# A change to a kernel

A Trainium2 kernel in Tile for eight cores. Each change is traced through the code before it is run; then its result is given, and at the end why.

## The inputs

From the reference program:

~~~python
kernel_name = 'mk_recurrent_d1_jaxref_r4_f56dfe'
_drawn_inputs = setup_float32
def setup_float32(seed: int=0):
    np.random.seed(seed)
    _w = jnp.asarray
    def _L0_attn_setup():
        import jax, jax.numpy as jnp
        import numpy as np
        HEADS = 16
        key = jax.random.key(0)
        ks = jax.random.split(key, 5)
        B, T, D = (2, 512, 512)
        s = 0.02
        return {'x': jax.random.normal(ks[0], (B, T, D), dtype=jnp.float32), 'Wq': jax.random.normal(ks[1], (D, D), dtype=jnp.float32) * s, 'Wk': jax.random.normal(ks[2], (D, D), dtype=jnp.float32) * s, 'Wv': jax.random.normal(ks[3], (D, D), dtype=jnp.float32) * s, 'Wo': jax.random.normal(ks[4], (D, D), dtype=jnp.float32) * s}
    _L0_attn_in = _L0_attn_setup()
    def _L0_ffn_setup():
        import jax, jax.numpy as jnp
        import numpy as np
        LN_EPS = 1e-05
        Q_EPS = 1e-05
        def ternary_quantize(w):
            scale = jnp.mean(jnp.abs(w))
            return jnp.clip(jnp.round(w / (scale + Q_EPS)), -1.0, 1.0)
        def layernorm(x, gamma, beta):
            mu = jnp.mean(x, axis=-1, keepdims=True)
            var = jnp.mean(jnp.square(x - mu), axis=-1, keepdims=True)
            return (x - mu) * jax.lax.rsqrt(var + LN_EPS) * gamma + beta
        key = jax.random.key(0)
        k_x, k_w = jax.random.split(key)
        B, S, D_IN, D_OUT = (4, 512, 512, 512)
        x = jax.random.normal(k_x, (B, S, D_IN), dtype=jnp.float32)
        std = np.sqrt(2.0 / D_OUT).astype(np.float32)
        weight = jax.random.normal(k_w, (D_OUT, D_IN), dtype=jnp.float32) * std
        bias = jnp.zeros((D_OUT,), dtype=jnp.float32)
        ln_gamma = jnp.ones((D_IN,), dtype=jnp.float32)
        ln_beta = jnp.zeros((D_IN,), dtype=jnp.float32)
        return {'x': x, 'weight': weight, 'bias': bias, 'ln_gamma': ln_gamma, 'ln_beta': ln_beta}
    _L0_ffn_in = _L0_ffn_setup()
    _d = {'L0_attn_x': _L0_attn_in['x'], 'L0_attn_Wq': _L0_attn_in['Wq'], 'L0_attn_Wk': _L0_attn_in['Wk'], 'L0_attn_Wv': _L0_attn_in['Wv'], 'L0_attn_Wo': _L0_attn_in['Wo'], 'L0_ffn_weight': _L0_ffn_in['weight'], 'L0_ffn_bias': _L0_ffn_in['bias'], 'L0_ffn_ln_gamma': _L0_ffn_in['ln_gamma'], 'L0_ffn_ln_beta': _L0_ffn_in['ln_beta']}
    _x0 = _d['L0_attn_x']
    _d['L0_attn_x'] = jax.random.normal(jax.random.fold_in(jax.random.key(0), 1), (2, 2048, 512), dtype=_x0.dtype)
    del _x0
    return _d
def setup_float32(seed=0):
    import zlib
    import numpy as np
    out = dict(_drawn_inputs(seed))
    spreads = {'L0_ffn_bias': (0.0, 0.8), 'L0_ffn_ln_gamma': (1.0, 0.6), 'L0_ffn_ln_beta': (0.0, 0.8)}
    factors = {'L0_attn_Wq': 8.0, 'L0_attn_Wk': 8.0}
    for name, (base, spread) in spreads.items():
        noise = np.random.default_rng([zlib.crc32(name.encode()), seed]).standard_normal(out[name].shape)
        drawn = base * np.exp(spread * noise) if base else spread * noise
        out[name] = jnp.asarray(drawn.astype(out[name].dtype))
    for name, factor in factors.items():
        out[name] = (out[name] * factor).astype(out[name].dtype)
    return out
def setup_inputs():
    return {k: jnp.asarray(v).astype(jnp.bfloat16) for k, v in setup_float32(0).items()}
~~~

## The kernel

This version passes the check below.

~~~python
from concourse import bass, mybir
from concourse.replica_groups import get_cc_xor_peer_info
ACT = mybir.ActivationFunctionType
OP = mybir.AluOpType
BF = mybir.dt.bfloat16
F32 = mybir.dt.float32
ENG = mybir.EngineType
N_CORES = 8
GROUPS = [list(range(N_CORES))]
T = 2048
D = 512
P = 128
NT = T // P
DH = 32
VW = 4 * DH
SCALE = 1.0 / (T ** 0.5)
EPS = 1e-5
CHUNKS = [(0, 256), (256, 512), (768, 512), (1280, 512), (1792, 256)]
OWN_TILES = [[0, 4], [1], [2], [3]]
W = 256
NS = T // W
def input_shard_spec():
    eight = ("core_a", "core_b", "hbm")
    return {
        "L0_attn_x": ("core_a", None, None),
        "L0_attn_Wq": (None, eight),
        "L0_attn_Wk": (None, eight),
        "L0_attn_Wv": (None, eight),
    }
def kernel(tc, ins, outs):
    nc = tc.nc
    x, out = ins["L0_attn_x"], outs[0]
    pid = nc.sync.partition_id()
    grp = nc.sync.snap(pid % 4)
    with (
        tc.sbuf_pool(name="const", bufs=1) as cst,
        tc.sbuf_pool(name="data", bufs=1) as dat,
        tc.sbuf_pool(name="work", bufs=2) as wrk,
        tc.sbuf_pool(name="probs", bufs=12) as prb,
        tc.sbuf_pool(name="hold", bufs=7) as hld,
        tc.psum_pool(name="ps_s", bufs=3) as ps_s,
        tc.psum_pool(name="ps_a", bufs=1) as ps_a,
        tc.psum_pool(name="ps_m", bufs=1) as ps_m,
    ):
        def bank(shape, dt, name):
            return ps_m.tile(shape, dt, name=name, tag="bank")
        def evac(on_act, dst, src):
            if on_act:
                nc.scalar.copy(dst, src)
            else:
                nc.vector.tensor_copy(dst, src)
        def own_of(i):
            k = next(k for k, m in enumerate(OWN_TILES) if i in m)
            r0 = sum(CHUNKS[m][1] // 4 for m in OWN_TILES[k] if m < i)
            return k, r0, CHUNKS[i][1] // 4
        xown = [dat.tile([P, D], BF, name=f"xown{k}") for k in range(4)]
        ends = x[:, :, :].rearrange("o (q r) d -> (o q) r d", r=256)[0:8:7, bass.ds(grp * 64, 64), :]
        nc.sync.dma_start(out=xown[0][:], in_=ends)
        for i in (1, 2, 3):
            t0, w = CHUNKS[i]
            src = x[0:1, t0:t0 + w, :][:, bass.ds(grp * P, P), :].rearrange("o p d -> (o p) d")
            nc.sync.dma_start(out=xown[i][:], in_=src)
        wsb = {}
        for name in ("Wk", "Wq", "Wv"):
            w = cst.tile([P, 4, 64], BF, name=f"w_{name}")
            nc.scalar.dma_start(out=w[:], in_=ins[f"L0_attn_{name}"][:, :].rearrange("(k p) c -> p k c", p=P))
            wsb[name] = w
        fw = cst.tile([P, 4, D], BF, name="fw")
        nc.sync.dma_start(out=fw[:], in_=ins["L0_ffn_weight"][:, :].rearrange("(k p) c -> p k c", p=P))
        wo = cst.tile([P, 4, D], BF, name="wo")
        gb = cst.tile([8, P], BF, name="gb")
        brow = cst.tile([1, D], BF, name="brow")
        def late_loads():
            nc.sync.dma_start(out=gb[0:4, :], in_=ins["L0_ffn_ln_gamma"][:].rearrange("(k p) -> k p", p=P))
            nc.sync.dma_start(out=gb[4:8, :], in_=ins["L0_ffn_ln_beta"][:].rearrange("(k p) -> k p", p=P))
            nc.sync.dma_start(out=brow[:], in_=ins["L0_ffn_bias"][:].rearrange("(o d) -> o d", o=1))
            nc.sync.dma_start(out=wo[:], in_=ins["L0_attn_Wo"][:, :].rearrange("(k p) c -> p k c", p=P))
        half = cst.tile([P, 4], F32, name="half")
        nc.gpsimd.memset(half[:], -0.5)
        idn = cst.tile([P, P], BF, name="idn")
        nc.gpsimd.memset(idn[:], 1.0)
        nc.gpsimd.affine_select(out=idn[:], in_=idn[:], pattern=[[-1, P]], base=0, channel_multiplier=1,
                                compare_op=OP.is_equal, fill=0.0)
        ones = cst.tile([1, P], BF, name="ones")
        nc.vector.memset(ones[:], 1.0)
        warm = cst.tile([1, 1], F32, name="warm")
        nc.scalar.activation(warm[:], half[0:1, 0:1], ACT.Exp)
        V = cst.tile([P, NT, VW], BF, name="V")
        fil = cst.tile([P, D], BF, name="fil")
        nc.vector.memset(fil[:], 0.0)
        ones_f = cst.tile([P, P], F32, name="ones_f")
        after = cst.tile([P, NT], BF, name="after")
        one = cst.tile([P, DH], BF, name="one")
        zero = cst.tile([P, D], BF, name="zero")
        vsum = cst.tile([P, NT], F32, name="vsum")
        def late_constants():
            nc.gpsimd.memset(ones_f[:], 1.0)
            nc.gpsimd.memset(one[:], 1.0)
            nc.gpsimd.memset(vsum[:], 0.0)
            nc.gpsimd.iota(after[:], pattern=[[-1, NT]], base=NT - 1, channel_multiplier=0,
                           allow_small_or_imprecise_dtypes=True)
        def spin(n):
            ps = bank([P, D], F32, "spin")
            for _ in range(n):
                nc.tensor.matmul(ps[:], lhsT=fil[:, 0:P], rhs=fil[:], start=True, stop=True)
        stt = [cst.tile([P, 6], F32, name=f"st{k}") for k in range(4)]
        mv = [cst.tile([P, 2], F32, name=f"mv{k}") for k in range(4)]
        rs = [cst.tile([P, 1], F32, name=f"rs{k}") for k in range(4)]
        xn = [dat.tile([P, D], BF, name=f"xn{k}") for k in range(4)]
        xoT = [dat.tile([P, 4, P], BF, name=f"xoT{k}") for k in range(4)]
        def stats(k):
            nc.vector.bn_stats(stt[k][:], xown[k][:])
            nc.vector.bn_aggr(mv[k][:], stt[k][:])
            nc.vector.tensor_scalar_add(rs[k][:], mv[k][:, 1:2], EPS)
            nc.gpsimd.tensor_tensor(rs[k][:], rs[k][:], half[:, 0:1], op=OP.pow)
        def norm(k):
            nc.vector.tensor_scalar(xn[k][:], xown[k][:], mv[k][:, 0:1], rs[k][:, 0:1], OP.subtract, OP.mult)
        def tr_own(k):
            tp = bank([P, 4, P], BF, "tp")
            for d in range(4):
                nc.tensor.transpose(tp[:, d, :], xn[k][:, d * P:(d + 1) * P], idn[:])
            yield 0.3
            evac(k < 2, xoT[k][:], tp[:])
        def send(dst, src, **pattern):
            cc, sems = link
            sem = sems.pop(0)
            inc = cc.remote_dma_broadcast_einops(dst, src, remote_sem=sem, **pattern)
            cc.wait_inc(sem, inc, acquire=[dst])
        def gather(got, rows):
            cc, sems = link
            sem = sems.pop(0)
            for arm in tc.SwitchCoreId([ENG.Pool], n=128):
                rank = arm.logical % N_CORES
                to = [get_cc_xor_peer_info(arm.logical ^ rank ^ r, r, node_id_4=arm.node_id_4) for r in range(N_CORES)]
                if rank:
                    cc.remote_dma(got[rows, rank, :], got[rows, 0, :], remote_sem=sem, pid=to[rank].peer_pid,
                                  routing_id=to[rank].peer_routing_id, dma_engine_mask=to[rank].peer_dma_mask)
                else:
                    total = sum(bin(to[r].peer_dma_mask).count("1") for r in range(1, N_CORES))
                    cc.wait_inc(sem, total, acquire=[got[rows, :, :]])
        xg = [dat.tile([P, N_CORES, 4, w // 4], BF, name=f"xg{i}") for i, (t0, w) in enumerate(CHUNKS)]
        def share(i):
            k, r0, n = own_of(i)
            send(xg[i][:], xoT[k][:, :, r0:r0 + n], repeat="R p k f -> S p R k f")
        qT, kT = {}, {}
        def place(c):
            i = next(i for i, (t0, w) in enumerate(CHUNKS) if t0 <= c * W < t0 + w)
            n = CHUNKS[i][1] // 4
            return i, (c * W - CHUNKS[i][0]) // n, W // n
        def proj_kq(c, name, ps=None, on_act=False):
            i, g0, ng = place(c)
            if ps is None:
                ps = bank([P, W], F32, "proj")[:]
            pz = ps.rearrange("p (g f) -> p g f", g=ng)
            for k in range(4):
                for b in range(2):
                    nc.tensor.matmul(pz[64 * b:64 * b + 64, :, :], lhsT=wsb[name][:, k, :],
                                     rhs=xg[i][:, 4 * b + g0:4 * b + g0 + ng, k, :], start=k == 0, stop=k == 3,
                                     tile_position=(0, 64 * b), skip_group_check=True)
                yield W * 0.00055
            to = kT if name == "Wk" else qT
            to[c] = dat.tile([P, W], BF, name=f"{name}{c}")
            evac(on_act, to[c][:], ps)
        def proj_v(j):
            i, g0, ng = place(j // 2)
            per = ng // 2
            n = P // per
            ps = bank([P, 2, 64], F32, "vps")
            for b in range(2):
                for k in range(4):
                    for u in range(per):
                        g = g0 + (j % 2) * per + u
                        nc.tensor.matmul(ps[u * n:(u + 1) * n, b, :], lhsT=xg[i][:, 4 * b + g, k, :],
                                         rhs=wsb["Wv"][:, k, :], start=k == 0, stop=k == 3,
                                         tile_position=(0, u * n), skip_group_check=True)
                yield 0.16
            nc.vector.tensor_scalar_mul(V[:, j, :], ps[:].rearrange("p b e -> p (b e)"), 0.5)
        mine = [dat.tile([64, 2, w], BF, name=f"mine{i}") for i, (t0, w) in enumerate(CHUNKS)]
        acc, probs, held = {}, {}, {}
        def make_bins(c):
            full = [(j, 0, W) for j in range(2 * c)]
            bins = [[(2 * c, 0, W), (2 * c + 1, P, W - P)]]
            return bins + [full[k:k + 2] for k in range(0, len(full), 2)]
        BINS = [make_bins(c) for c in range(NS)]
        def scores(c, q):
            t0 = c * W
            b = BINS[c][q]
            sc = [ps_s.tile([P, 2, 512], F32, name="sc") for h in range(2)]
            at = 0
            for (j, off, n) in b:
                for g in range(4):
                    r = slice(32 * g, 32 * g + 32)
                    nc.tensor.matmul(sc[g % 2][:, g // 2, at:at + n], lhsT=kT[j // 2][r, j % 2 * P:(j % 2 + 1) * P],
                                     rhs=qT[c][r, off:off + n], start=True, stop=True,
                                     tile_position=(32 * g, 0))
                at += n
            for h in range(2):
                pt = prb.tile([P, 2, 512], BF, name="pt")
                nc.scalar.activation(pt[:, :, 0:at], sc[h][:, :, 0:at], ACT.Exp, scale=SCALE)
                at2 = 0
                for (j, off, n) in b:
                    if j * P >= t0:
                        d = pt[:, :, at2:at2 + P]
                        nc.gpsimd.affine_select(out=d, in_=d, pattern=[[0, 2], [1, P]], base=0,
                                                channel_multiplier=-1, compare_op=OP.is_ge, fill=1.0)
                    at2 += n
                probs[c, q, h] = pt
        def values(c, q):
            b = BINS[c][q]
            last = q == len(BINS[c]) - 1
            if q == 0:
                acc[c] = ps_a.tile([P, 2, W], F32, name="acc")
            ps = acc[c]
            if q == 0:
                for g in range(4):
                    nc.tensor.matmul(ps[32 * g:32 * g + 32, 1, :], lhsT=one[:],
                                     rhs=after[:, 2 * c:2 * c + 2].unsqueeze(2).broadcast_to([P, 2, P]),
                                     start=True, stop=False, tile_position=(0, 32 * g), skip_group_check=True)
            pts = [probs.pop((c, q, h)) for h in range(2)]
            at = 0
            for z, (j, off, n) in enumerate(b):
                for part in range(2):
                    for g in range(4):
                        nc.tensor.matmul(ps[32 * g:32 * g + 32, part, off:off + n],
                                         lhsT=one[:] if part else V[:, j, g * DH:(g + 1) * DH],
                                         rhs=pts[g % 2][:, g // 2, at:at + n], start=False,
                                         stop=last and z == len(b) - 1,
                                         tile_position=(0, 32 * g), skip_group_check=True)
                at += n
            if last:
                if c == NS - 1:
                    finished("sums", *(f"s{e}" for e in range(NS - 1)))
                    for a in range(2):
                        invert(c, acc[c], a)
                        normalise(c, acc[c], a)
                    swap(c)
                else:
                    held[c] = hld.tile([P, 2, W], F32, name="held")
                    nc.vector.tensor_copy(held[c][:], acc.pop(c)[:])
        recvs = [dat.tile([P, N_CORES, w // 4], BF, name=f"recv{i}") for i, (t0, w) in enumerate(CHUNKS)]
        gots = [dat.tile([P, N_CORES, D], BF, name=f"got{k}") for k in range(4)]
        rec = {}
        def invert(c, src, a):
            if a == 0:
                rec[c] = wrk.tile([P, W], F32, name="rec")
            t = slice(a * P, (a + 1) * P)
            nc.vector.reciprocal(rec[c][:, t], src[:, 1, t])
        def normalise(c, src, a):
            i = place(c)[0]
            at = c * W - CHUNKS[i][0] + a * P
            j = 2 * c + a
            for b in range(2):
                r = slice(64 * b, 64 * b + 64)
                nc.vector.scalar_tensor_tensor(mine[i][:, b, at:at + P], src[r, 0, a * P:(a + 1) * P], vsum[r, j:j + 1],
                                         rec[c][r, a * P:(a + 1) * P], op0=OP.add, op1=OP.mult)
        def swap(c):
            i = place(c)[0]
            t0, w = CHUNKS[i]
            if (c + 1) * W == t0 + w:
                send(recvs[i][0:64, :, :], mine[i][:].rearrange("p b (g f) -> p (b g) f", f=w // 4), rearrange="R p S f -> S p R f")
        def release(c):
            finished("sums")
            h = held.pop(c)
            for a in range(2):
                invert(c, h, a)
                yield
            i = place(c)[0]
            at = c * W - CHUNKS[i][0]
            o = h[:, 0, :].rearrange("p (a t) -> p a t", t=P)
            nc.gpsimd.tensor_tensor(o, o, vsum[:, 2 * c:2 * c + 2].unsqueeze(2).broadcast_to([P, 2, P]), OP.add)
            for b in range(2):
                r = slice(64 * b, 64 * b + 64)
                nc.gpsimd.tensor_tensor(mine[i][:, b, at:at + W], h[r, 0, :], rec[c][r, :], OP.mult)
            swap(c)
        def tile_sums():
            ps = bank([P, NT], F32, "vs")
            for m in range(NT - 1, 0, -1):
                for g in range(4):
                    nc.tensor.matmul(ps[32 * g:32 * g + 32, 0:m], lhsT=V[:, m, g * DH:(g + 1) * DH], rhs=one[:, 0:m],
                                     start=m == NT - 1, stop=m == 1, tile_position=(0, 32 * g), skip_group_check=True)
            yield 1.0
            nc.vector.tensor_copy(vsum[:, 0:NT - 1], ps[:, 0:NT - 1])
        wqT = cst.tile([P, 4, D], BF, name="wqT")
        wgT = cst.tile([P, 4, D], BF, name="wgT")
        gbT = cst.tile([P, 8], F32, name="gbT")
        betaB = cst.tile([P, 4, P], BF, name="betaB")
        bias2 = cst.tile([P, D], F32, name="bias2")
        wqn = cst.tile([P, 4, D], BF, name="wqn")
        tot = cst.tile([P, 1], F32, name="tot")
        cc2 = cst.tile([P, 4], F32, name="cc2")
        fwf = fw[:].rearrange("p k c -> p (k c)")
        def weight_sum():
            nc.scalar.activation(wqn[:].rearrange("p k c -> p (k c)"), fwf, ACT.Abs, accum_out=tot[:])
        thr = cst.tile([P, 2], F32, name="thr")
        def threshold():
            ps = bank([P, 1], F32, "totp")
            nc.tensor.matmul(ps[:], lhsT=ones_f[:], rhs=tot[:], start=True, stop=True)
            c = 0.5 / (D * D)
            nc.vector.tensor_scalar(thr[:, 0:1], ps[:], c, 0.5 * EPS, OP.mult, OP.add)
            nc.vector.tensor_scalar(thr[:, 1:2], ps[:], -c, -0.5 * EPS, OP.mult, OP.add)
            yield
        def quantize(k):
            finished("thr")
            lo = wrk.tile([P, D], BF, name="lo")
            nc.vector.tensor_scalar(lo[:], fw[:, k, :], thr[:, 1:2], None, OP.is_lt)
            nc.vector.scalar_tensor_tensor(wqn[:, k, :], fw[:, k, :], thr[:, 0:1], lo[:], op0=OP.is_gt, op1=OP.subtract)
            yield
        def gate_terms():
            tg = bank([P, 8], BF, "tg")
            nc.tensor.transpose(tg[:], gb[:], idn[0:8, 0:8])
            yield
            nc.vector.tensor_copy(gbT[:], tg[:])
        def gate_scales():
            finished("gt")
            nc.vector.tensor_copy(betaB[:], gbT[:, 4:8].unsqueeze(2).broadcast_to([P, 4, P]))
            den = cst.tile([P, 4], F32, name="den2")
            for k in range(4):
                nc.vector.tensor_scalar(den[:, k:k + 1], mv[k][:, 1:2], 1.0 + EPS, EPS * EPS, OP.mult, OP.add)
            nc.vector.reciprocal(den[:], den[:])
            for k in range(4):
                nc.vector.scalar_tensor_tensor(cc2[:, k:k + 1], mv[k][:, 1:2], EPS, den[:, k:k + 1],
                                               op0=OP.add, op1=OP.mult)
            root = cst.tile([P, 4], F32, name="root")
            nc.gpsimd.memset(root[:], 0.5)
            nc.gpsimd.tensor_tensor(cc2[:], cc2[:], root[:], op=OP.pow)
            yield
        def quant_tr(k):
            finished(f"qz{k}", "gt")
            tp = bank([P, D], BF, "tp")
            for a in range(4):
                nc.tensor.transpose(tp[:, a * P:(a + 1) * P], wqn[:, a, k * P:(k + 1) * P], idn[:])
            yield 0.3
            nc.vector.tensor_copy(wqT[:, k, :], tp[:])
            nc.vector.tensor_scalar(wgT[:, k, :], wqT[:, k, :], gbT[:, k:k + 1], None, OP.mult)
        def gate_bias(z):
            finished("gs", *(f"qt{k}" for k in range(4)))
            cols = slice(z * 256, (z + 1) * 256)
            ps = bank([P, 256], F32, "bps")
            nc.tensor.matmul(ps[:], lhsT=ones[:], rhs=brow[:, cols], start=True, stop=False)
            for k in range(4):
                nc.tensor.matmul(ps[:], lhsT=betaB[:, k, :], rhs=wqT[:, k, cols], start=False, stop=k == 3)
            yield 0.5
            nc.vector.tensor_copy(bias2[:, cols], ps[:])
        gate = [cst.tile([P, D], F32, name=f"gate{k}") for k in range(4)]
        hs = {}
        def make_gate(a, z):
            finished(f"gb{z}")
            cols = slice(z * 256, (z + 1) * 256)
            ps = bank([P, 256], F32, "hps")
            for k in range(4):
                nc.tensor.matmul(ps[:], lhsT=xoT[a][:, k, :], rhs=wgT[:, k, cols], start=k == 0, stop=k == 3)
            yield 0.5
            if z == 0:
                hs[a] = wrk.tile([P, D], F32, name="h")
            nc.vector.scalar_tensor_tensor(hs[a][:, cols], ps[:], cc2[:, a:a + 1], bias2[:, cols], op0=OP.mult, op1=OP.add)
            if z:
                th = wrk.tile([P, D], F32, name="th")
                nc.scalar.activation(th[:], hs[a][:], ACT.Tanh, scale=0.5)
                def last():
                    nc.vector.scalar_tensor_tensor(gate[a][:], th[:], 1.0, hs[a][:], op0=OP.add, op1=OP.mult)
                    yield
                side(state["now"] + 2, f"gate{a}", last)
        def deliver(i, z):
            t0, w = CHUNKS[i]
            own, r0, n = own_of(i)
            rows = slice(r0, r0 + n)
            cols = slice(z * 256, (z + 1) * 256)
            recv, got = recvs[i], gots[own]
            finished(f"g{own}1", f"gate{own}", *(f"s{c}" for c in range((t0 + w) // W) if c < NS - 1))
            if z == 0:
                nc.vector.tensor_copy(recv[64:P, 0::2, :], recv[0:64, 1::2, :])
            ps = bank([P, 256], F32, "ops")
            for k in range(4):
                nc.tensor.matmul(ps[rows, :], lhsT=recv[:, 2 * k, :], rhs=wo[:, k, cols], start=k == 0, stop=k == 3,
                                 tile_position=(0, r0), skip_group_check=True)
            yield 0.5
            sg = wrk.tile([P, 256], F32, name="sg")
            nc.vector.tensor_tensor(sg[rows, :], ps[rows, :], gate[own][rows, cols], OP.mult)
            nc.vector.tensor_tensor(got[rows, 0, cols], sg[rows, :], xown[own][rows, cols], OP.add)
            if z == 0:
                return
            gather(got, rows)
            for b in range(2):
                dst = out[b, t0:t0 + w, :].rearrange("(g i) d -> i g d", g=4)
                nc.sync.dma_start(out=dst, in_=got[rows, 4 * b:4 * b + 4, :])
        order = [(c, q) for c in range(NS) for q in range(len(BINS[c]))]
        tasks, sides, done, state = [], [], set(), {"now": 0, "cur": None}
        def task(at, name, f, *a):
            tasks.append((name, at, f, a))
        def side(at, name, f, *a):
            sides.append((name, at, f, a))
        def piece():
            t = next((t for t in tasks if t[1] <= state["now"]), None)
            if t:
                tasks.remove(t)
                for _ in t[2](*t[3]):
                    pass
                done.add(t[0])
        def side_piece():
            if state["cur"] is None:
                t = next((t for t in sides if t[1] <= state["now"]), None)
                if t is None:
                    return
                sides.remove(t)
                state["cur"] = t[0], t[2](*t[3])
            name, gen = state["cur"]
            try:
                next(gen)
            except StopIteration:
                done.add(name)
                state["cur"] = None
        def finished(*names):
            for n in names:
                if n in done:
                    continue
                t = next((t for t in tasks if t[0] == n), None)
                if t:
                    tasks.remove(t)
                    for _ in t[2](*t[3]):
                        pass
                    done.add(n)
                    continue
                if state["cur"]:
                    for _ in state["cur"][1]:
                        pass
                    done.add(state["cur"][0])
                    state["cur"] = None
                    if n in done:
                        continue
                t = next(t for t in sides if t[0] == n)
                sides.remove(t)
                for _ in t[2](*t[3]):
                    pass
                done.add(n)
        def run(*gens):
            for g in gens:
                for _ in g:
                    pass
        for j in range(4):
            task(0, f"v{j}", proj_v, j)
        for n in ("Wk", "Wq"):
            task(1, f"{n}2", proj_kq, 2, n)
        for j in (4, 5):
            task(1, f"v{j}", proj_v, j)
        for c in (3, 4):
            for n in ("Wk", "Wq"):
                task(3, f"{n}{c}", proj_kq, c, n)
        for j in (6, 7, 8, 9):
            task(4, f"v{j}", proj_v, j)
        task(5, "thr", threshold)
        for k in range(4):
            side(6, f"qz{k}", quantize, k)
        for c in (5, 6):
            for n in ("Wk", "Wq"):
                task(6, f"{n}{c}", proj_kq, c, n)
        for j in range(10, 16):
            task(7, f"v{j}", proj_v, j)
        task(8, "sums", tile_sums)
        task(8, "gt", gate_terms)
        side(11, "gs", gate_scales)
        for c, z in enumerate((9, 9, 9, 12, 17, 23, 30)):
            side(z, f"s{c}", release, c)
        for k in range(4):
            task(11, f"qt{k}", quant_tr, k)
        for z in range(2):
            task(12, f"gb{z}", gate_bias, z)
        for n in ("Wk", "Wq"):
            task(13, f"{n}7", proj_kq, 7, n)
        for i in range(4):
            for z in range(2):
                task((13, 14, 17, 19)[i], f"g{i}{z}", make_gate, i, z)
            for z in range(2):
                task((16, 18, 23, 34)[i], f"d{i}{z}", deliver, i, z)
        queue = []
        def attend():
            c, q = queue.pop(0)
            for j in {j for j, _, _ in BINS[c][q]}:
                finished(f"v{j}")
            values(c, q)
        link = [None, None]
        shared = [t[:] for t in (*xg, *recvs, *gots)]
        with (
            tc.manual_schedule(engines={ENG.PE, ENG.DVE, ENG.Activation, ENG.Pool}),
            tc.collective(replica_groups=GROUPS, shared_outs=shared, sems=15) as cc,
        ):
            link[:] = cc, list(cc.sems)
            late_constants()
            spin(14)
            stats(0)
            stats(1)
            norm(0)
            run(tr_own(0))
            share(0)
            norm(1)
            run(tr_own(1))
            share(1)
            spin(7)
            stats(2)
            stats(3)
            norm(2)
            norm(3)
            run(proj_kq(0, "Wk", ps_s.tile([P, 2, 512], F32, name="sc")[:, 0, 0:W], True),
                proj_kq(0, "Wq", ps_a.tile([P, 2, W], F32, name="acc")[:, 0, :]), tr_own(2))
            share(2)
            late_loads()
            for z, (c, q) in enumerate(order):
                state["now"] = z
                if z == 3:
                    nc.vector.memset(zero[:], 0.0)
                    for g in gots:
                        nc.sync.dma_start(out=g[:, 1:N_CORES, :], in_=zero[:].unsqueeze(1).broadcast_to([P, N_CORES - 1, D]))
                if z == 9:
                    for g in gots:
                        nc.vector.memset(g[:, 1, 0:1], 0.0)
                if q == 0 and c > 1:
                    finished(f"Wk{c}")
                    finished(f"Wq{c}")
                scores(c, q)
                queue.append((c, q))
                if z == 0:
                    weight_sum()
                    run(proj_kq(1, "Wk", ps_s.tile([P, 2, 512], F32, name="sc")[:, 0, 0:W]),
                        proj_kq(1, "Wq", ps_a.tile([P, 2, W], F32, name="acc")[:, 0, :]), tr_own(3))
                    share(3)
                    share(4)
                    continue
                piece()
                side_piece()
                if len(queue) > 2:
                    attend()
                piece()
            while queue:
                piece()
                side_piece()
                attend()
            finished(*(t[0] for t in tasks + sides))
            run(deliver(4, 0), deliver(4, 1))
~~~

## The check

Each version is built for the chip and then run in the instruction-level simulator with its race detector on. The run must end, and the outputs must be finite and agree with the reference within bounds. A version can fail by a data race, a semaphore race, a deadlock, NaN or inf, wrong values, a read of memory that it has not written, or a refusal by the build. The simulator fills memory that was never written with NaN and refuses most reads of bytes that still belong to an earlier tile. Tile gives a tile its slot at its first write; tiles of one tag take their slots in the order in which the code first writes them, while other ready work may be reordered; a deadlock over slots is found when the kernel is built.

## Change 1, to the kernel above

~~~diff
--- before.py
+++ after.py
@@ -239,7 +239,7 @@
                     nc.vector.tensor_copy(held[c][:], acc.pop(c)[:])
         recvs = [dat.tile([P, N_CORES, w // 4], BF, name=f"recv{i}") for i, (t0, w) in enumerate(CHUNKS)]
         gots = [dat.tile([P, N_CORES, D], BF, name=f"got{k}") for k in range(4)]
-        rec = {}
+        rec, sent = {}, {}
         def invert(c, src, a):
             if a == 0:
                 rec[c] = wrk.tile([P, W], F32, name="rec")
@@ -257,6 +257,7 @@
             i = place(c)[0]
             t0, w = CHUNKS[i]
             if (c + 1) * W == t0 + w:
+                sent[i] = state["now"]
                 send(recvs[i][0:64, :, :], mine[i][:].rearrange("p b (g f) -> p (b g) f", f=w // 4), rearrange="R p S f -> S p R f")
         def release(c):
             finished("sums")
@@ -386,11 +387,11 @@
         order = [(c, q) for c in range(NS) for q in range(len(BINS[c]))]
         tasks, sides, done, state = [], [], set(), {"now": 0, "cur": None}
         def task(at, name, f, *a):
-            tasks.append((name, at, f, a))
+            tasks.append((name, at if callable(at) else lambda: at, f, a))
         def side(at, name, f, *a):
             sides.append((name, at, f, a))
         def piece():
-            t = next((t for t in tasks if t[1] <= state["now"]), None)
+            t = next((t for t in tasks if t[1]() <= state["now"]), None)
             if t:
                 tasks.remove(t)
                 for _ in t[2](*t[3]):
@@ -466,11 +467,14 @@
             task(12, f"gb{z}", gate_bias, z)
         for n in ("Wk", "Wq"):
             task(13, f"{n}7", proj_kq, 7, n)
+        def arrived(i):
+            return lambda: sent[i] + 5 if i in sent and f"gate{own_of(i)[0]}" in done else len(order)
+        for i in range(4):
+            for z in range(2):
+                task(arrived(i), f"d{i}{z}", deliver, i, z)
         for i in range(4):
             for z in range(2):
                 task((13, 14, 17, 19)[i], f"g{i}{z}", make_gate, i, z)
-            for z in range(2):
-                task((16, 18, 23, 34)[i], f"d{i}{z}", deliver, i, z)
         queue = []
         def attend():
             c, q = queue.pop(0)
~~~

### Trace

1. The hunks in order.
   - `rec, sent = {}, {}` adds a Python dict.
   - `swap` records `sent[i] = state["now"]` before its send.
   - `task` wraps a number in a lambda, and `piece` calls `t[1]()`.
   - The `d{i}{z}` tasks get the time `arrived(i)` and now stand ahead of all `g{i}{z}` tasks. Issue order changes for the PE, DVE, Activation and Pool, and so does use of tags `bank`, `h`, `th`, `sg`, `rec`. No shape changes.

2. Do the Python closures bind correctly? `lambda: at` ends at the comma and `at` is a parameter of `task`; `arrived(i)` binds its own `i`. `side_piece` still compares integers for `sides`, and `finished` reads only `t[0]`, `t[2]`, `t[3]`. An unsent chunk returns `len(order)` = 36 while `now` stops at 35, so it does not fire. This closes.

3. Do the semaphores still suffice? There are 5 shares, 5 swaps and 5 gathers, which pop 15 of `sems=15`. Every core runs the same Python order, so the pops match.

4. Could a peer's gather land before the zero fill of `gots`? The memset at z == 9 touches each `g` after the fill, on DVE. Every release issues its DVE `invert` later, `mine` depends on `rec`, and a peer's `deliver` reads `recv` filled by that send. The chain is intact.

5. What did the old `deliver` also do? It calls `finished(f"g{own}1", f"gate{own}", ...)`, which forces the side `gate{own}`. The old list was g00, g01, d00, d01, g10, ... so gate0 was issued before g20. The new `arrived` waits until the gate is already done, so it forces nothing inside the loop. Does some other line issue gate0 before the third `h` tile is written? `wrk` has `bufs=2`. The schedule decides.

6. Hand run, with two pieces and one side step per z from z = 1.
   - z=1,2: v0..v3. z=3: Wk2 and Wq2 forced, then v4, v5. z=4,5: Wk3, Wq3, Wk4, Wq4.
   - z=6: v6, side qz0 (forces thr), v7. z=7: v8, v9. z=8,9: Wk5, Wq5, Wk6, Wq6. z=10 to 12: v10..v15.
   - z=13: sums, gt. z=14,15: qt0..qt3. z=16: gb0, gb1. z=17: Wk7, Wq7.
   - Each `quantize` takes two side steps: qz0 6-7, qz1 8-9, qz2 10-11, qz3 12-13. gs takes 14-15.
   - s0 has two yields, so it takes 16, 17, 18, and `sent[0]` = 18.

7. Continue.
   - z=18: the first piece is g00, then the side ends s0, then g01. g01 writes the rest of `hs[0]`, issues the tanh and appends gate0 with time 20 at the end of `sides`.
   - z=19: `arrived(0)` is 36 because gate0 is not done. Pieces are g10 and g11, which write `hs[1]` and append gate1 with time 21. The side step starts s1.
   - z=20: the first piece skips all d tasks and takes g20 (time 17). `finished("gb0")` returns at once. g20 makes a third tile, `hs[a] = wrk.tile([P, D], F32, name="h")`, and its `scalar_tensor_tensor` writes it on DVE.

8. Could gate0 already be issued by then? Its time is 20, and `side_piece` at z=20 comes after the first piece. `state["cur"]` is s1 anyway, and s2, s3 and s4 precede gate0 in the list. `attend` forces only `v{j}`, and the calls at q == 0 force only `Wk`/`Wq`. So `last()`, which reads `hs[0][:]` and `th`, is issued on DVE after the g20 write.

9. Follow the slots. Tag `h` has two slots, held by `hs[0]` and `hs[1]`. Both still have a later DVE reader in `nc.vector.scalar_tensor_tensor(gate[a][:], th[:], 1.0, hs[a][:], ...)`. The first write of `hs[2]` must wait for the release of `hs[0]`, which depends on that reader. Both instructions are on DVE, and `tc.manual_schedule(engines={... ENG.DVE ...})` names that engine as scheduled by hand in the code's order. The Trainium skill's PSUM page states that the VectorE queue is strict FIFO, so the reader cannot overtake the waiting write. The cycle closes inside one queue.

10. `th` has the same shape: g21 would need a third `th` while the first two await gate0 and gate1. `recv` is safe, as d{i}0 still precedes d{i}1, and `sg` is safe, as each deliver issues its read on DVE right after its write. `bank` tiles are allocated after each task's `finished` calls, so nesting does not interleave them.

11. Weighing: closures, semaphore count and zero-fill ordering hold. The slot cycle over `h` at g20 is certain from the printed order and would be met when the kernel is built, before any value exists. The forecast is a deadlock. The small doubt is whether the hand schedule could let gate0 ahead of g20.

Verdict before the run: it deadlocks (chance of passing: 5 in 100).

### Result

The version deadlocked.

~~~text
concourse.bass_interp.DeadlockException: Deadlock detected!
Tile h_1552 (needed by I-1553, InstTensorScalarPtr from kernel.py::356) is waiting for a slot of tag 'h' (without tag= or offset=, a tile's tag is its name) of pool 'work' (bufs=2); all of that tag's slots are held by h_1455, h_1505.
Tile hps_1571 (needed by I-1572, InstMatmult from kernel.py::352) is waiting for a slot of tag 'bank' of pool 'ps_m' (bufs=1); all of that tag's slots are held by hps_1547.
If the tiles on a line above must be live at the same time, raise bufs= for their tag or give some of them another tag.
Core 0, ins I-1554, InstReciprocal from kernel.py::247 deadlocked waiting for instruction I-1553, InstTensorScalarPtr from kernel.py::356 to start in instruction I-1554
Core 0, ins I-1573, InstMatmult from kernel.py::352 deadlocked waiting for instruction I-1572, InstMatmult from kernel.py::352 to start in instruction I-1573
Core 0, ins I-1574, InstMatmult from kernel.py::352 deadlocked waiting for instruction I-1573, InstMatmult from kernel.py::352 to start in instruction I-1574
Core 0, ins I-1576, InstTensorScalarPtr from kernel.py::356 deadlocked waiting for instruction I-1575, InstMatmult from kernel.py::352 to complete in instruction I-1576
Core 0, ins I-1576, InstTensorScalarPtr from kernel.py::356 deadlocked waiting for instruction I-1554, InstReciprocal from kernel.py::247 to start in instruction I-1576
Core 0, ins I-1578, InstActivation from kernel.py::359 deadlocked waiting for instruction I-1553, InstTensorScalarPtr from kernel.py::356 to complete in instruction I-1578
Core 0, ins I-1578, InstActivation from kernel.py::359 deadlocked waiting for instruction I-1576, InstTensorScalarPtr from kernel.py::356 to complete in instruction I-1578
Core 0, ins I-1581, InstMatmult from kernel.py::193 deadlocked waiting for instruction I-1575, InstMatmult from kernel.py::352 to start in instruction I-1581
Core 0, ins I-1582, InstMatmult from kernel.py::193 deadlocked wait
~~~

## Trying a fix

Steps 7 to 9 found it: h_1552 is `hs[2]` of g20, and h_1455 and h_1505 are `hs[0]` and `hs[1]`. hps_1571 follows, since hps_1547 awaits I-1553. gate{a-2} must be issued before tile a; mending `make_gate` also covers step 10's `th`.

~~~diff
--- before.py
+++ after.py
@@ -346,5 +346,5 @@
         hs = {}
         def make_gate(a, z):
-            finished(f"gb{z}")
+            finished(f"gb{z}", *(f"gate{e}" for e in range(a - 1)))
             cols = slice(z * 256, (z + 1) * 256)
             ps = bank([P, 256], F32, "hps")
~~~

g20 now issues the reader of `hs[0]` first and g30 that of `hs[1]`, before a `bank` tile is taken, so `h` and `th` stay within two slots. The call drains s1 and s2 early; both have started, and neither uses `bank`. `arrived(0)` then opens at 23, `arrived(1)` at 26; gate2 and gate3 wait behind s6, with no third `h` tile left. The 15 sends keep one order on all cores. A hidden second fault is the remaining risk. Chance of passing: 91 in 100.

The patched version passed the check.

The run confirms that the patched order builds and passes; it was not run on a chip. The patch cures the fault: each reader is issued before the write that reuses its slot. It gives up some spreading of side work, since g20 drains s1 and g30 drains s2. More `bufs` for `h` and `th` would be another place to mend, at the price of space. The mending of `th` was not tested alone.

## Why change 1 failed

The rule that decides the case: where both run on one engine in the list of `tc.manual_schedule`, the last use of a slot's earlier tile has to be issued before the first write that needs the slot. The order comes from the code, and the message gives the slot shortage. Before the change, d00 at z=19 forced gate0 and d10 at z=21 forced gate1, both before g20.

On a chip. The build stops while the instructions are being ordered, so no program exists and nothing reaches a chip.

The trace in hindsight. The forecast was right, and by the true cause. Steps 5 to 9 decide it.

Step 8 has one false statement: "`attend` forces only `v{j}`". `attend` also calls `values`, which for c == 7 and the last bin calls `finished("sums", ...)` with s0 to s6. That point is not reached by z=20, so the finding stands.

Step 11's doubt, "whether the hand schedule could let gate0 ahead of g20", is settled: it could not. Step 10's third `th` is a related weakness, not named in the message: its first write is on Activation and the awaited reader is on DVE, so a cycle there needs DVE work ahead of the reader that waits for Activation. The patched version covers it, because gate0 is issued before g21 and gate1 before g31.

To carry over. When tasks in a hand-ordered kernel are moved or given a readiness test, list what the old task forced through its `finished` call. Then count, per tag, how many tiles still await their last reader when the next first write is issued on that reader's engine, or on an engine whose later work something ahead of the reader waits for.
